# A change to a kernel

A Trainium2 kernel in raw Bass. Each change is traced through the code before it is run; then its result is given, and at the end why.

## The inputs

From the reference program:

~~~python
kernel_name = 'mk_dlrm_tower_d1_rec_r8_f699b3'
~~~

The reference program's inputs, by name, type and shape:

~~~text
dense_ctx: float32 [2048, 16]
ids: int32 [2048, 27]
tbl_0: float32 [125000, 128]
tbl_1: float32 [12500, 128]
tbl_2: float32 [12500, 128]
tbl_3: float32 [1000, 128]
tbl_4: float32 [12500, 128]
tbl_5: float32 [1000, 128]
tbl_6: float32 [12500, 128]
tbl_7: float32 [1000, 128]
tbl_8: float32 [1000, 128]
tbl_9: float32 [12500, 128]
tbl_10: float32 [1250, 128]
tbl_11: float32 [1000, 128]
tbl_12: float32 [12500, 128]
tbl_13: float32 [1000, 128]
tbl_14: float32 [1000, 128]
tbl_15: float32 [1000, 128]
tbl_16: float32 [1250, 128]
tbl_17: float32 [12500, 128]
tbl_18: float32 [1250, 128]
tbl_19: float32 [12500, 128]
tbl_20: float32 [12500, 128]
tbl_21: float32 [1250, 128]
tbl_22: float32 [1000, 128]
tbl_23: float32 [1000, 128]
tbl_24: float32 [1000, 128]
tbl_25: float32 [1000, 128]
tbl_26: float32 [1000, 128]
W_top1: float32 [367, 512]
b_top1: float32 [512]
W_top2: float32 [512, 256]
b_top2: float32 [256]
W_top3: float32 [256, 1]
~~~

## The kernel

This version passes the check below.

~~~python
from contextlib import ExitStack
import numpy as np
import concourse.bass as bass
from concourse import mybir
F32 = mybir.dt.float32
F32R = mybir.dt.float32r
I32 = mybir.dt.int32
ALU = mybir.AluOpType
ACT = mybir.ActivationFunctionType
P = 128
BATCH = 2048
NF = 27
DIM = 128
DENSE = 16
HID1, HID2 = 512, 256
M1, M2 = HID1 // P, HID2 // P
TILES = 2
PAIR = TILES * P
PAIRS = BATCH // PAIR
LAST = PAIRS - 1
VOCAB_ONEHOT = 1000
ROWS = 125
ROWS_PER = VOCAB_ONEHOT // ROWS
ONEHOT = [3, 5, 7, 8, 11, 13, 14, 15, 22, 23, 26]
GATHERED = [f for f in range(NF) if f not in ONEHOT]
NG, NO = len(GATHERED), len(ONEHOT)
SLOT_FEATURE = GATHERED + ONEHOT
ONEHOT_RING = 3
SETS = [list(range(NO // 2)), list(range(NO // 2, NO))]
HELD = max(len(features) for features in SETS)
LOOKUPS = [(0, 0, 2), (1, 0, 1), (1, 1, 2), (0, 2, 2), (1, 3, 2), (0, 4, 2), (1, 5, 2), (0, 6, 2), (1, 7, 1)]
IDS_SLOTS = 5
EMB_BANKS = 3
TURNS_A_BANK = 4
TURN_BANKS = -(-NG // TURNS_A_BANK)
def list_lookups():
    out, pieces = [], 0
    for group, p0, pairs in LOOKUPS:
        for k in SETS[group]:
            out.append((p0, k, p0, pairs, pieces))
            pieces += pairs
    return out
LOOKUP_LIST = list_lookups()
def list_banks():
    out = []
    for p in range(PAIRS):
        looks = [("look", i) for i, lookup in enumerate(LOOKUP_LIST) if lookup[0] == p]
        turns = [[("turn", p * TILES + t, n) for n in range(TURN_BANKS)] for t in range(TILES)]
        cut = len(looks) * 3 // 5
        end = len(looks) - 1 if p == 0 else len(looks)
        out += looks[:cut] + turns[0] + looks[cut:end] + turns[1] + looks[end:]
    return out
BANK_LIST = list_banks()
BANK_INDEX = {bank: i for i, bank in enumerate(BANK_LIST)}
HALVES, ABREAST = 2, 2
QUARTERS = HALVES * ABREAST
GROUPS = P // QUARTERS
GRAM_COLS = ABREAST * NF
HALF_ROWS = P // HALVES
GRAM_PART = HALF_ROWS + GRAM_COLS
GROUPS_A_BANK = 8
GRAM_BANKS = 2
TILE_GRAMS = GROUPS // GROUPS_A_BANK
PAIR_GRAMS = TILES * TILE_GRAMS
RUN = TILES * GROUPS
SHIFTS = 14
FIRSTS = NF - 1
STEP_FIRSTS = (9, 9, 8)
STEPS = len(STEP_FIRSTS)
DENSE_PART = 0
DENSE_AT = 32
STORE_ROWS = 32
PAD = STORE_ROWS - NF
DRAM_ROWS = NF + 2 * PAD
MLP_CHUNKS = M1 + TILES
LAST_CHUNKS = M1 + 1
STAGES = 4
NQ = P
QUAD = 1
DENSE_COLUMN = (STEPS - 1) * P + DENSE_PART
def product_place(first, shift):
    step = min(first // STEP_FIRSTS[0], STEPS - 1)
    place = (shift - 1) * STEP_FIRSTS[step] + first - step * STEP_FIRSTS[0]
    if step == STEPS - 1:
        place += DENSE
    return step, place
def folded_pairs():
    seen, out = set(), []
    for first in range(FIRSTS):
        for shift in range(1, SHIFTS + 1):
            row, other = divmod(first * NF + first + shift, NF)
            pair = frozenset((row, other))
            if pair in seen:
                continue
            seen.add(pair)
            step, place = product_place(first, shift)
            slot = row if place >= row else row - NF
            out.append((step * P + place - slot, slot, other))
    assert len(out) == NF * (NF - 1) // 2
    return out
def build(nc, dense_t, ids_rows, ids_onehot, gathered_tables, onehot_tables, w1, w2, w3, b1, b2, out):
    with ExitStack() as ctx:
        def sb(name, shape, dt=F32):
            return ctx.enter_context(nc.sbuf_tensor(name, shape, dt))
        def sem(name):
            return ctx.enter_context(nc.semaphore(name))
        def bank(name):
            return ctx.enter_context(nc.psum_tensor(name, [P, 512], F32))
        idx = sb("idx", [P, PAIRS, TILES * NG], I32)
        ids_b = sb("ids_b", [P, IDS_SLOTS, TILES * PAIR], I32)
        rows = sb("rows", [P, TILES, NG, DIM])
        emb = sb("emb", [P, TILES, P, NF])
        gram = sb("gram", [P, ABREAST, NF, RUN])
        z = sb("z", [P, STEPS, PAIR])
        table_hi = sb("table_hi", [P, NO, ROWS_PER, DIM], F32R)
        table_lo = sb("table_lo", [P, NO, ROWS_PER, DIM], F32R)
        onehot = sb("onehot", [P, ONEHOT_RING, ROWS_PER * PAIR], F32R)
        ident = sb("ident", [P, P])
        w1_sb = sb("w1_sb", [P, STEPS, HID1])
        w2_sb = sb("w2_sb", [P, M1, HID2])
        columns = sb("columns", [P, M2 + M1 + M2])
        w3_sb = columns[:, 0:M2]
        b1_sb = columns[:, M2:M2 + M1]
        b2_sb = columns[:, M2 + M1:]
        rows23 = sb("rows23", [P, 2, HID2])
        b2_row, w3_row = rows23[:, 0, :], rows23[:, 1, :]
        dense = sb("dense", [P, 2, PAIR])
        held = sb("held", [P, HELD, PAIR])
        h1 = sb("h1", [P, M1, PAIR])
        y = sb("y", [P, 2, TILES])
        row_id_i = z[:, STEPS - 1, 0:ROWS_PER].bitcast(I32)
        products = nc.dram_tensor("products", (2, DRAM_ROWS, NF, QUARTERS, RUN), F32)
        last_products = nc.dram_tensor("last_products", (TILES, DRAM_ROWS, NF, QUARTERS, GROUPS), F32)
        part = ROWS_PER * DIM
        gram_flat = gram[:, :, :, :].rearrange("p s j g -> p (s j g)")
        stages = [gram_flat[0:ROWS, k * part:(k + 1) * part] for k in range(STAGES - 1)]
        stages.append(h1[0:ROWS, :, :].rearrange("p m b -> p (m b)"))
        first_ids_i = rows23[0:NO, :, :].rearrange("k p b -> k (p b)").bitcast(I32)
        first_ids = z[0:NO, 0:2, :].rearrange("k p b -> k (p b)")
        emb_ps = [bank(f"emb_ps{i}") for i in range(EMB_BANKS)]
        gram_ps = [bank(f"gram_ps{i}") for i in range(GRAM_BANKS)]
        mlp_ps = [bank(f"mlp_ps{i}") for i in range(2)]
        row_id = bank("row_id")
        spread_ps = mlp_ps
        HALF_TABLE = part // GRAM_BANKS
        idx_loaded = [sem(f"idx_loaded{i}") for i in range(2)]
        ids_first = sem("ids_first")
        ids_first_f = sem("ids_first_f")
        ids_spread = sem("ids_spread")
        ids_loaded = [sem(f"ids_loaded{i}") for i in range(IDS_SLOTS)]
        table_loaded = [sem(f"table_loaded{i}") for i in range(NO)]
        weights_loaded = sem("weights_loaded")
        dense_loaded = [sem(f"dense_loaded{i}") for i in range(2)]
        dense_placed = sem("dense_placed")
        held_taken = sem("held_taken")
        held_placed = sem("held_placed")
        gathered = [[sem(f"gathered{t}_{i}") for i in range(TURN_BANKS)] for t in range(TILES)]
        ident_steps = sem("ident_steps")
        table_rounded = sem("table_rounded")
        table_shown = sem("table_shown")
        table_split = sem("table_split")
        numbered = sem("numbered")
        onehot_ready = sem("onehot_ready")
        onehot_read = sem("onehot_read")
        turned = sem("turned")
        emb_taken = sem("emb_taken")
        gram_full = sem("gram_full")
        gram_taken = sem("gram_taken")
        products_out = sem("products_out")
        z_loaded = sem("z_loaded")
        last_z_loaded = [sem(f"last_z_loaded{t}") for t in range(TILES)]
        last_products_out = [sem(f"last_products_out{t}") for t in range(TILES)]
        mlp_full = sem("mlp_full")
        mlp_taken = sem("mlp_taken")
        columns_loaded = sem("columns_loaded")
        rows_spread = sem("rows_spread")
        rows_placed = sem("rows_placed")
        biased = sem("biased")
        scored = sem("scored")
        y_stored = [sem(f"y_stored{i}") for i in range(2)]
        Z_LOADS = STEPS
        TABLE_PARTS = ((0, 120), (120, ROWS))
        def step_places(step):
            first = DENSE if step == STEPS - 1 else 0
            return first, first + STEP_FIRSTS[step] * SHIFTS
        def stored_rows(q):
            half, s = divmod(q, ABREAST)
            row = half * HALF_ROWS + s * NF
            pad = PAD if q == QUARTERS - 1 else 0
            return row - pad, row - pad + STORE_ROWS, PAD - pad
        def turn_bank(n):
            return n * TURNS_A_BANK, min(TURNS_A_BANK, NG - n * TURNS_A_BANK)
        def turns_before(p, t, n=0):
            return (p * TILES + t) * TURN_BANKS + n
        def pieces_by(i):
            return LOOKUP_LIST[i][4] + LOOKUP_LIST[i][3]
        def tile_end(p, t):
            last = BANK_INDEX[("turn", p * TILES + t, TURN_BANKS - 1)]
            looks = [BANK_INDEX[("look", i)] for i, lookup in enumerate(LOOKUP_LIST) if lookup[0] == p]
            return max([last] + looks) + 1
        def store_position(engine, t, q):
            row, end, to = stored_rows(q)
            engine.dma_start(last_products[t, to:to + STORE_ROWS, :, q, :],
                             gram[row:end, q % ABREAST, :, t * GROUPS:(t + 1) * GROUPS]
                             ).then_inc(last_products_out[t], 16)
        block = ctx.enter_context(nc.Block())
        @block.sync
        def _(sp):
            def load_ids(i):
                _, k, p0, pairs, _ = LOOKUP_LIST[i]
                if i - NO >= IDS_SLOTS:
                    sp.wait_ge(onehot_ready, pieces_by(i - IDS_SLOTS))
                slot = (i - NO) % IDS_SLOTS
                width = pairs * PAIR
                sp.dma_start(ids_b[:, slot, 0:width], ids_onehot[k:k + 1, p0 * PAIR:p0 * PAIR + width]
                             .rearrange("k b -> (k b)").partition_broadcast(P)).then_inc(ids_loaded[slot], 16)
            def lookups_of(p):
                return [i for i, lookup in enumerate(LOOKUP_LIST) if lookup[0] == p]
            def load_dense(p):
                if p >= 2:
                    sp.wait_ge(dense_placed, p - 1)
                sp.dma_start(dense[DENSE_AT:DENSE_AT + DENSE, p % 2, :], dense_t[:, p * PAIR:(p + 1) * PAIR]
                             ).then_inc(dense_loaded[p % 2], 16)
            def load_table(n):
                if n >= STAGES:
                    sp.wait_ge(table_split, (n - STAGES + 1) * GRAM_BANKS)
                table = onehot_tables[n].rearrange("(p j) d -> p (j d)", j=ROWS_PER)
                for p0, p1 in TABLE_PARTS:
                    sp.dma_start(stages[n % STAGES][p0:p1, :], table[p0:p1, :]).then_inc(table_loaded[n], 16)
            def store_products(p):
                sp.wait_ge(gram_taken, (p + 1) * PAIR_GRAMS)
                for q in range(QUARTERS):
                    row, end, to = stored_rows(q)
                    sp.dma_start(products[p % 2, to:to + STORE_ROWS, :, q, :], gram[row:end, q % ABREAST, :, :]
                                 ).then_inc(products_out, 16)
            def entries(p, step):
                first = step * STEP_FIRSTS[0]
                offset = ((p % 2 * DRAM_ROWS + PAD) * NF + first * (NF + 1) + 1) * PAIR
                return bass.AP(products, offset, [[PAIR, SHIFTS], [(NF + 1) * PAIR, STEP_FIRSTS[step]], [1, PAIR]])
            def store_tile(t):
                sp.wait_ge(gram_taken, LAST * PAIR_GRAMS + (t + 1) * TILE_GRAMS)
                for q in range(QUARTERS if t == 0 else QUARTERS // 2):
                    store_position(sp, t, q)
            def tile_entries(t, step):
                first = step * STEP_FIRSTS[0]
                offset = ((t * DRAM_ROWS + PAD) * NF + first * (NF + 1) + 1) * P
                return bass.AP(last_products, offset, [[P, SHIFTS], [(NF + 1) * P, STEP_FIRSTS[step]], [1, P]])
            def load_tile_z(t):
                sp.wait_ge(mlp_full, (LAST - 1) * MLP_CHUNKS + M1)
                sp.wait_ge(last_products_out[t], QUARTERS * 16)
                c0 = t * P
                for step in range(STEPS):
                    first, end = step_places(step)
                    sp.dma_start(z[first:end, step, c0:c0 + P], tile_entries(t, step)).then_inc(last_z_loaded[t], 16)
            def load_z(p):
                if p > 0:
                    sp.wait_ge(mlp_full, (p - 1) * MLP_CHUNKS + M1)
                sp.wait_ge(products_out, (p + 1) * QUARTERS * 16)
                for step in range(STEPS):
                    first, end = step_places(step)
                    sp.dma_start(z[first:end, step, :], entries(p, step)).then_inc(z_loaded, 16)
            def store_y(p):
                sp.wait_ge(scored, (p + 1) * TILES)
                sp.dma_start(out[p * PAIR:(p + 1) * PAIR, :].rearrange("(s t) o -> s (t o)", t=TILES), y[:, p % 2, :]
                             ).then_inc(y_stored[p % 2], 16)
            def store_tile_y(t):
                sp.wait_ge(scored, LAST * TILES + t + 1)
                first = LAST * PAIR + t * P
                sp.dma_start(out[first:first + P, :], y[:, LAST % 2, t:t + 1]).then_inc(y_stored[LAST % 2], 16)
            sp.dma_start(idx[:, 0, :], ids_rows[0, :, :]).then_inc(idx_loaded[0], 16)
            sp.dma_start(first_ids_i, ids_onehot[:, 0:2 * PAIR]).then_inc(ids_first, 16)
            for n in range(NO):
                load_table(n)
                if n == STAGES - 1:
                    for dst, src in ((w3_sb, w3), (b1_sb, b1), (b2_sb, b2)):
                        sp.dma_start(dst, src).then_inc(columns_loaded, 16)
            sp.dma_start(idx[:, 1:PAIRS, :], ids_rows[1:PAIRS, :, :].rearrange("a p f -> p a f")
                         ).then_inc(idx_loaded[1], 16)
            for dst, src in ((w1_sb[:], w1), (w2_sb[:], w2)):
                sp.dma_start(dst, src).then_inc(weights_loaded, 16)
            load_dense(0)
            load_dense(1)
            for i in lookups_of(1)[:IDS_SLOTS]:
                load_ids(i)
            for p in range(PAIRS):
                if p > 0:
                    for i in lookups_of(p)[IDS_SLOTS:]:
                        load_ids(i)
                    store_products(p - 1)
                    load_z(p - 1)
                    if p + 1 < PAIRS:
                        load_dense(p + 1)
                if 0 < p < LAST:
                    for i in lookups_of(p + 1)[:IDS_SLOTS]:
                        load_ids(i)
                if 0 < p < PAIRS - 1:
                    store_y(p - 1)
            store_tile(0)
            load_tile_z(0)
            store_y(LAST - 1)
            store_tile(1)
            load_tile_z(1)
            for t in range(TILES):
                store_tile_y(t)
            for par in range(2):
                sp.wait_ge(y_stored[par], 16 * (PAIRS // 2 + (TILES - 1 if par == LAST % 2 else 0)))
        @block.gpsimd
        def _(pool):
            nc.gpsimd.memset(ident[:], 0.0).then_inc(ident_steps, 1)
            nc.gpsimd.iota(row_id_i[:], pattern=[[1, ROWS_PER]], base=0,
                           channel_multiplier=ROWS_PER).then_inc(ident_steps, 1)
            pool.wait_ge(ident_steps, 2)
            nc.gpsimd.affine_select(out=ident[:], in_=ident[:], compare_op=ALU.not_equal, fill=1.0,
                                    base=0, pattern=[[-1, P]], channel_multiplier=1).then_inc(ident_steps, 1)
            def lookups_done(p, n):
                looks = [i for i, lookup in enumerate(LOOKUP_LIST) if lookup[0] == p]
                pool.wait_ge(onehot_read, pieces_by(looks[:n][-1] if n else looks[-1]))
            def keep_back(p, t, f):
                n = f // TURNS_A_BANK
                if p > 0 and f % TURNS_A_BANK == 0:
                    pool.wait_ge(turned, turns_before(p - 1, t, n + 1))
                if p == 0:
                    if (t, f) == (0, 12):
                        lookups_done(0, 1)
                    elif (t, f) == (1, 0):
                        lookups_done(0, 2)
                    elif (t, f) == (1, 8):
                        lookups_done(0, 3)
                elif p == 1:
                    if (t, f) == (0, 8):
                        lookups_done(0, NO - 2)
                    elif (t, f) == (1, 0):
                        pool.wait_ge(gram_full, TILE_GRAMS)
                    elif (t, f) == (1, 8):
                        lookups_done(1, 2)
                elif t == 0:
                    chunk = (p - 2) * MLP_CHUNKS
                    grams = (p - 1) * PAIR_GRAMS
                    if f == 0:
                        lookups_done(p - 1, 0)
                    elif f == 2:
                        pool.wait_ge(mlp_full, chunk + M1 // 2)
                    elif f == 4:
                        pool.wait_ge(mlp_full, chunk + M1)
                    elif f == 6:
                        pool.wait_ge(turned, turns_before(p, 0))
                    elif f == 8:
                        pool.wait_ge(mlp_full, chunk + M1 + TILES)
                    elif f == 10:
                        pool.wait_ge(gram_full, grams + TILE_GRAMS // 2)
                    elif f == 12:
                        pool.wait_ge(gram_full, grams + TILE_GRAMS)
                    elif f == 14:
                        pool.wait_ge(gram_full, grams + TILE_GRAMS + TILE_GRAMS // 2)
                elif f == 0:
                    pool.wait_ge(gram_full, p * PAIR_GRAMS)
                elif f == 4:
                    lookups_done(p, 1)
                elif f == 6:
                    lookups_done(p, 2)
                elif f == 8:
                    lookups_done(p, 3)
                elif f == 10:
                    pool.wait_ge(turned, turns_before(p, 1))
                elif f == 12:
                    lookups_done(p, 4)
                elif f == 14:
                    lookups_done(p, 5)
            for p in range(PAIRS):
                if p < 2:
                    pool.wait_ge(idx_loaded[p], 16)
                for t in range(TILES):
                    for n in range(TURN_BANKS):
                        first, size = turn_bank(n)
                        for f in range(first, first + size):
                            if f % 2 == 0:
                                keep_back(p, t, f)
                            col = t * NG + f
                            pool.indirect_dma_start(
                                out=rows[:, t, f, :], out_offset=None, in_=gathered_tables[f],
                                in_offset=bass.IndirectOffsetOnAxis(ap=idx[:, p, col:col + 1], axis=0),
                            ).then_inc(gathered[t][n], 16)
        @block.tensor
        def _(pe):
            def free_emb_bank(bank):
                b = BANK_INDEX[bank]
                if b >= EMB_BANKS:
                    pe.wait_ge(emb_taken, b - EMB_BANKS + 1)
                return emb_ps[b % EMB_BANKS]
            def look_up(i):
                _, k, p0, pairs, piece = LOOKUP_LIST[i]
                ps = free_emb_bank(("look", i))
                if i < NO:
                    pe.wait_ge(table_split, (k + 1) * GRAM_BANKS)
                chunks = ROWS_PER // pairs
                width = pairs * PAIR
                for part in range(pairs):
                    pe.wait_ge(onehot_ready, piece + part + 1)
                    columns = onehot[0:ROWS, (piece + part) % ONEHOT_RING, :].rearrange("p (j b) -> p j b", b=width)
                    for c in range(chunks):
                        j = part * chunks + c
                        nc.tensor.matmul(ps[:, 0:width], table_hi[0:ROWS, k, j, :], columns[:, c, :],
                                         start=j == 0, stop=False)
                        last = nc.tensor.matmul(ps[:, 0:width], table_lo[0:ROWS, k, j, :], columns[:, c, :],
                                                start=False, stop=j == ROWS_PER - 1)
                    last.then_inc(onehot_read, 1)
            def turn(p, t):
                for n in range(TURN_BANKS):
                    ps = free_emb_bank(("turn", p * TILES + t, n))
                    first, size = turn_bank(n)
                    pe.wait_ge(gathered[t][n], (p + 1) * 16 * size)
                    for f in range(size):
                        last = nc.tensor.transpose(ps[:, f * P:(f + 1) * P], rows[:, t, first + f, :], ident[:])
                    last.then_inc(turned, 1)
            def gram_products(p, t):
                pe.wait_ge(emb_taken, tile_end(p, t))
                for i in range(TILE_GRAMS):
                    a = p * PAIR_GRAMS + t * TILE_GRAMS + i
                    if a >= GRAM_BANKS:
                        pe.wait_ge(gram_taken, a - GRAM_BANKS + 1)
                    ps = gram_ps[a % GRAM_BANKS]
                    for b in range(GROUPS_A_BANK):
                        group = i * GROUPS_A_BANK + b
                        for half in range(HALVES):
                            first = group * QUARTERS + half * ABREAST
                            samples = emb[:, t, first:first + ABREAST, :].rearrange("d s f -> d (s f)")
                            last = nc.tensor.matmul(
                                ps[half * HALF_ROWS:half * HALF_ROWS + GRAM_COLS, b * GRAM_COLS:(b + 1) * GRAM_COLS],
                                samples, samples, start=True, stop=True)
                    last.then_inc(gram_full, 1)
            def layer1(p, t0, c0, c1):
                pe.wait_ge(dense_placed, p + 1)
                for m in range(M1):
                    if m >= 2:
                        pe.wait_ge(mlp_taken, (p + t0) * M1 + m - 1)
                    elif p + t0 > 0:
                        pe.wait_ge(scored, p * TILES + 1 if t0 else (p - 1) * TILES + m + 1)
                    ps = mlp_ps[m % 2]
                    for s in range(STEPS):
                        k = P if s == STEPS - 1 else STEP_FIRSTS[s] * SHIFTS
                        last = nc.tensor.matmul(ps[:, 0:c1 - c0], w1_sb[0:k, s, m * P:(m + 1) * P], z[0:k, s, c0:c1],
                                                start=s == 0, stop=s == STEPS - 1)
                    last.then_inc(mlp_full, 1)
            def layer2(p, t0, t1):
                pe.wait_ge(mlp_taken, (p + t0) * M1 + M1)
                for t in range(t0, t1):
                    for k in range(M1):
                        last = nc.tensor.matmul(mlp_ps[t][:, 0:HID2], h1[:, k, t * P:(t + 1) * P], w2_sb[:, k, :],
                                                start=k == 0, stop=k == M1 - 1)
                    last.then_inc(mlp_full, 1)
            def spread_rows():
                pe.wait_ge(columns_loaded, 3 * 16)
                for n, column in enumerate((b2_sb, w3_sb)):
                    for m in range(M2):
                        c0 = n * HID2 + m * P
                        last = nc.tensor.matmul(mlp_ps[0][:, c0:c0 + P], column[:, m:m + 1].broadcast_to([P, P]),
                                                ident[:], start=True, stop=True)
                last.then_inc(rows_spread, 1)
            def spread_ids(k):
                width = LOOKUP_LIST[k][3] * PAIR
                nc.tensor.matmul(spread_ps[k % len(spread_ps)][0:ROWS, 0:width],
                                 ident[0:NO, k:k + 1].broadcast_to([NO, ROWS]), first_ids[:, 0:width],
                                 start=True, stop=True).then_inc(ids_spread, 1)
            pe.wait_ge(ident_steps, 3)
            pe.wait_ge(ids_first_f, 1)
            for k in range(len(spread_ps)):
                spread_ids(k)
            for p in range(PAIRS):
                looks = [i for i, lookup in enumerate(LOOKUP_LIST) if lookup[0] == p]
                for i in looks:
                    if i == looks[len(looks) * 3 // 5]:
                        turn(p, 0)
                    if p == 0 and i == looks[-1]:
                        turn(p, 1)
                    look_up(i)
                    if i + len(spread_ps) < NO:
                        spread_ids(i + len(spread_ps))
                if p == LAST:
                    gram_products(p, 0)
                if p > 0:
                    if p == 1:
                        pe.wait_ge(weights_loaded, 2 * 16)
                        pe.wait_ge(rows_placed, 1)
                    pe.wait_ge(z_loaded, p * Z_LOADS * 16)
                    layer1(p - 1, 0, 0, PAIR)
                if 0 < p < LAST:
                    turn(p, 1)
                if p > 0:
                    layer2(p - 1, 0, TILES)
                else:
                    spread_rows()
                if p < LAST:
                    gram_products(p, 0)
                if p == LAST:
                    turn(p, 1)
                gram_products(p, 1)
            for t in range(TILES):
                pe.wait_ge(last_z_loaded[t], Z_LOADS * 16)
                layer1(LAST, t, t * P, (t + 1) * P)
                layer2(LAST, t, t + 1)
        @block.vector
        def _(dve):
            def make_onehot(i, part):
                _, k, p0, pairs, piece = LOOKUP_LIST[i]
                width = pairs * PAIR
                chunks = ROWS_PER // pairs
                if i < NO:
                    dve.wait_ge(ids_spread, k + 1)
                    ids, row = spread_ps[k % len(spread_ps)][0:ROWS, 0:width], row_id_i
                else:
                    slot = (i - NO) % IDS_SLOTS
                    dve.wait_ge(ids_loaded[slot], ((i - NO) // IDS_SLOTS + 1) * 16)
                    ids, row = ids_b[0:ROWS, slot, 0:width], row_id
                seq = piece + part
                if seq >= ONEHOT_RING:
                    dve.wait_ge(onehot_read, seq - ONEHOT_RING + 1)
                operands = [ids.unsqueeze(1).broadcast_to([ROWS, chunks, width]),
                            row[0:ROWS, part * chunks:(part + 1) * chunks].unsqueeze(2).broadcast_to(
                                [ROWS, chunks, width])]
                if i < NO:
                    operands.reverse()
                nc.vector.tensor_tensor(
                    onehot[0:ROWS, seq % ONEHOT_RING, :].rearrange("p (j b) -> p j b", b=width),
                    *operands, ALU.is_equal).then_inc(onehot_ready, 1)
            dve.wait_ge(ids_first, 16)
            nc.vector.tensor_copy(first_ids, first_ids_i).then_inc(ids_first_f, 1)
            dve.wait_ge(ident_steps, 2)
            nc.vector.tensor_copy(row_id[:, 0:ROWS_PER], row_id_i[:]).then_inc(numbered, 1)
            dve.wait_ge(numbered, 1)
            for n in range(NO):
                make_onehot(n, 0)
                dve.wait_ge(table_loaded[n], 16 * len(TABLE_PARTS))
                for i in range(GRAM_BANKS):
                    dve.wait_ge(table_shown, n * GRAM_BANKS + i + 1)
                    c0 = i * HALF_TABLE
                    nc.vector.tensor_tensor(
                        table_lo[0:ROWS, n, :, :].rearrange("p j d -> p (j d)")[:, c0:c0 + HALF_TABLE],
                        stages[n % STAGES][:, c0:c0 + HALF_TABLE], gram_ps[i][0:ROWS, 0:HALF_TABLE],
                        ALU.subtract).then_inc(table_split, 1)
                for part in range(1, LOOKUP_LIST[n][3]):
                    make_onehot(n, part)
            def score(p, t):
                n = p * TILES + t
                chunk = LAST * MLP_CHUNKS + t * LAST_CHUNKS if p == LAST else p * MLP_CHUNKS + t
                dve.wait_ge(mlp_full, chunk + M1 + 1)
                ps = mlp_ps[t][:, 0:HID2]
                nc.vector.tensor_tensor(ps, ps, b2_row, ALU.add).then_inc(biased, 1)
                dve.wait_ge(biased, n + 1)
                if p >= 2:
                    dve.wait_ge(y_stored[p % 2], p // 2 * 16)
                nc.vector.scalar_tensor_tensor(ps, ps, 0.0, w3_row, ALU.max, ALU.mult,
                                               accum_out=y[:, p % 2, t:t + 1]).then_inc(scored, 1)
            dve.wait_ge(rows_placed, 1)
            for p in range(1, PAIRS):
                pieces = [(i, part) for i, lookup in enumerate(LOOKUP_LIST) if lookup[0] == p
                          for part in range(lookup[3])]
                for i, part in pieces[:ONEHOT_RING]:
                    make_onehot(i, part)
                if p >= 2:
                    for t in range(TILES):
                        score(p - 2, t)
                for i, part in pieces[ONEHOT_RING:]:
                    make_onehot(i, part)
            for p in (LAST - 1, LAST):
                for t in range(TILES):
                    score(p, t)
        @block.scalar
        def _(act):
            def round_table(n):
                act.wait_ge(table_loaded[n], 16 * len(TABLE_PARTS))
                rounded = table_hi[0:ROWS, n, :, :].rearrange("p j d -> p (j d)")
                nc.scalar.copy(rounded, stages[n % STAGES]).then_inc(table_rounded, 1)
            def show_table(n):
                rounded = table_hi[0:ROWS, n, :, :].rearrange("p j d -> p (j d)")
                act.wait_ge(table_rounded, n + 1)
                for i in range(GRAM_BANKS):
                    if n > 0:
                        act.wait_ge(table_split, (n - 1) * GRAM_BANKS + i + 1)
                    c0 = i * HALF_TABLE
                    nc.scalar.copy(gram_ps[i][0:ROWS, 0:HALF_TABLE], rounded[:, c0:c0 + HALF_TABLE].bitcast(F32)
                                   ).then_inc(table_shown, 1)
            def take_lookup(i):
                _, k, _, pairs, _ = LOOKUP_LIST[i]
                act.wait_ge(onehot_read, pieces_by(i))
                ps = emb_ps[BANK_INDEX[("look", i)] % EMB_BANKS]
                if pairs == 2:
                    nc.scalar.copy(held[:, k if k < len(SETS[0]) else k - len(SETS[0]), :], ps[:, PAIR:2 * PAIR]).then_inc(held_taken, 1)
                nc.scalar.copy(emb[:, :, :, NG + k], ps[:, 0:PAIR].rearrange("d (t b) -> d t b", t=TILES)
                               ).then_inc(emb_taken, 1)
            def place_held(p):
                for n, (group, p0, pairs) in enumerate(LOOKUPS):
                    if p0 == p - 1 and pairs == 2:
                        act.wait_ge(held_taken, sum((pairs - 1) * len(SETS[g]) for g, _, pairs in LOOKUPS[:n + 1]))
                        slot, size = NG + SETS[group][0], len(SETS[group])
                        nc.scalar.copy(emb[:, :, :, slot:slot + size].rearrange("d t b f -> d (t b) f"),
                                       held[:, 0:size, :].rearrange("d f b -> d b f")).then_inc(held_placed, 1)
                        act.wait_ge(held_placed, sum(pairs - 1 for _, _, pairs in LOOKUPS[:n + 1]))
            def take_turned(p, t):
                for n in range(TURN_BANKS):
                    act.wait_ge(turned, turns_before(p, t, n + 1))
                    first, size = turn_bank(n)
                    ps = emb_ps[BANK_INDEX[("turn", p * TILES + t, n)] % EMB_BANKS]
                    nc.scalar.copy(emb[:, t, :, first:first + size],
                                   ps[:, 0:size * P].rearrange("d (f b) -> d b f", f=size)).then_inc(emb_taken, 1)
            def take_gram(p, t):
                if t == 0 and p > 0:
                    act.wait_ge(products_out, p * QUARTERS * 16)
                for i in range(TILE_GRAMS):
                    a = p * PAIR_GRAMS + t * TILE_GRAMS + i
                    act.wait_ge(gram_full, a + 1)
                    g0 = t * GROUPS + i * GROUPS_A_BANK
                    nc.scalar.copy(
                        gram[0:GRAM_PART, :, :, g0:g0 + GROUPS_A_BANK].rearrange("r s j g -> r (s j) g"),
                        gram_ps[a % GRAM_BANKS][0:GRAM_PART, 0:GROUPS_A_BANK * GRAM_COLS].rearrange(
                            "r (g c) -> r c g", c=GRAM_COLS)).then_inc(gram_taken, 1)
            def take_layer1(chunk, c0, c1):
                for m in range(M1):
                    act.wait_ge(mlp_full, chunk + m + 1)
                    columns_in = mlp_ps[m % 2][:, 0:c1 - c0]
                    if c1 - c0 == PAIR:
                        samples = columns_in.rearrange("p (r t g) -> p t g r", r=QUARTERS // TILES, t=TILES)
                        placed = h1[:, m, :].rearrange("p (t g r) -> p t g r", t=TILES, r=QUARTERS // TILES)
                    else:
                        samples = columns_in.rearrange("p (q g) -> p g q", q=QUARTERS)
                        placed = h1[:, m, c0:c1].rearrange("p (g q) -> p g q", q=QUARTERS)
                    nc.scalar.activation(placed, samples, ACT.Relu, bias=b1_sb[:, m:m + 1]).then_inc(mlp_taken, 1)
            def place_dense(p):
                act.wait_ge(dense_loaded[p % 2], (p // 2 + 1) * 16)
                spans = [(0, PAIR)] if p < LAST else [(t * P, (t + 1) * P) for t in range(TILES)]
                for c0, c1 in spans:
                    last = nc.scalar.copy(
                        z[DENSE_PART:DENSE_PART + DENSE, STEPS - 1, c0:c1].rearrange("d (q g) -> d q g", q=QUARTERS),
                        dense[DENSE_AT:DENSE_AT + DENSE, p % 2, c0:c1].rearrange("d (g q) -> d q g", q=QUARTERS))
                last.then_inc(dense_placed, 1)
            ahead = EMB_BANKS + 1
            for n in range(ahead):
                round_table(n)
                if n < 2:
                    show_table(n)
            for p in range(PAIRS):
                place_held(p)
                looks = [i for i, lookup in enumerate(LOOKUP_LIST) if lookup[0] == p]
                for i in looks:
                    if i == looks[len(looks) * 3 // 5]:
                        take_turned(p, 0)
                    if p == 0 and i == looks[-1]:
                        take_turned(p, 1)
                    take_lookup(i)
                    if i + 2 < NO:
                        show_table(i + 2)
                    if i + ahead < NO:
                        round_table(i + ahead)
                if p == LAST:
                    take_gram(p, 0)
                chunk = (p - 1) * MLP_CHUNKS
                if p > 0:
                    take_layer1(chunk, 0, PAIR)
                place_dense(p)
                if 0 < p < LAST:
                    take_turned(p, 1)
                if p == 0:
                    act.wait_ge(rows_spread, 1)
                    nc.scalar.copy(rows23[:, :, :].rearrange("p n h -> p (n h)"), mlp_ps[0][:, :]
                                   ).then_inc(rows_placed, 1)
                if p == 0:
                    act.wait_ge(table_split, NO * GRAM_BANKS)
                if p < LAST:
                    take_gram(p, 0)
                if p == LAST:
                    take_turned(p, 1)
                take_gram(p, 1)
            act.wait_ge(gram_taken, PAIRS * PAIR_GRAMS)
            for q in range(QUARTERS // 2, QUARTERS):
                store_position(act, TILES - 1, q)
            for t in range(TILES):
                take_layer1(LAST * MLP_CHUNKS + t * LAST_CHUNKS, t * P, (t + 1) * P)
def layer1_layout(w):
    laid = np.zeros((STEPS, P, HID1), w.dtype)
    for c, row, other in folded_pairs():
        i, j = sorted((SLOT_FEATURE[row], SLOT_FEATURE[other]))
        n = i * NF - i * (i + 1) // 2 + (j - i - 1)
        laid[c // NQ, (c % NQ) * QUAD + row] = w[n]
    q = DENSE_COLUMN % NQ
    laid[DENSE_COLUMN // NQ, q * QUAD:q * QUAD + DENSE] = w[NF * (NF - 1) // 2:]
    return laid.transpose(1, 0, 2)
def kernel(**inputs):
    import concourse.bacc as bacc
    from concourse.bass_utils import run_bass_kernel_spmd
    a = {k: np.asarray(v) for k, v in inputs.items()}
    ids = a["ids"]
    nc = bacc.Bacc("TRN2", target_bir_lowering=False, num_devices=1)
    arrays = {}
    def dram(name, array):
        arrays[name] = np.ascontiguousarray(array)
        return nc.dram_tensor(name, arrays[name].shape, mybir.dt.from_np(arrays[name].dtype),
                              kind="ExternalInput").ap()
    out = nc.dram_tensor("out", (BATCH, 1), F32, kind="ExternalOutput").ap()
    build(
        nc,
        dram("dense_t", a["dense_ctx"].T),
        dram("ids_rows", ids[:, GATHERED].reshape(PAIRS, TILES, P, NG).transpose(0, 2, 1, 3)
             .reshape(PAIRS, P, TILES * NG)),
        dram("ids_onehot", ids[:, ONEHOT].T),
        [dram(f"tbl_{f}_rows", a[f"tbl_{f}"]) for f in GATHERED],
        [dram(f"tbl_{f}_rows", a[f"tbl_{f}"]) for f in ONEHOT],
        dram("w1", layer1_layout(a["W_top1"])),
        dram("w2", a["W_top2"].reshape(M1, P, HID2).transpose(1, 0, 2)),
        dram("w3", a["W_top3"].reshape(M2, P).T),
        dram("b1", a["b_top1"].reshape(M1, P).T),
        dram("b2", a["b_top2"].reshape(M2, P).T),
        out,
    )
    r = run_bass_kernel_spmd(nc, [arrays], core_ids=[0])
    return r.results[0]["out"]
~~~

## The check

Each version is built for the chip and then run in the instruction-level simulator with its race detector on. The run must end, and the outputs must be finite and agree with the reference within bounds. A version can fail by a data race, a semaphore race, a deadlock, NaN or inf, wrong values, a read of memory that it has not written, or a refusal by the build. The simulator fills memory that was never written with NaN and refuses most reads of bytes that still belong to an earlier tile.

## Change 1, to the kernel above

~~~diff
--- before.py
+++ after.py
@@ -41,14 +41,20 @@
             pieces += pairs
     return out
 LOOKUP_LIST = list_lookups()
+def cycle_lookups(p):
+    return [i for i, lookup in enumerate(LOOKUP_LIST) if lookup[0] == p]
+def turns_ahead(p, at):
+    banks = [(t, n) for t in range(TILES if p == 0 else 1) for n in range(TURN_BANKS)]
+    n = at - (len(cycle_lookups(p)) - len(banks))
+    return banks[n:n + 1] if n >= 0 else []
 def list_banks():
     out = []
     for p in range(PAIRS):
-        looks = [("look", i) for i, lookup in enumerate(LOOKUP_LIST) if lookup[0] == p]
-        turns = [[("turn", p * TILES + t, n) for n in range(TURN_BANKS)] for t in range(TILES)]
-        cut = len(looks) * 3 // 5
-        end = len(looks) - 1 if p == 0 else len(looks)
-        out += looks[:cut] + turns[0] + looks[cut:end] + turns[1] + looks[end:]
+        for at, i in enumerate(cycle_lookups(p)):
+            out += [("turn", p * TILES + t, n) for t, n in turns_ahead(p, at)]
+            out.append(("look", i))
+        if p > 0:
+            out += [("turn", p * TILES + 1, n) for n in range(TURN_BANKS)]
     return out
 BANK_LIST = list_banks()
 BANK_INDEX = {bank: i for i, bank in enumerate(BANK_LIST)}
@@ -404,14 +410,13 @@
                         last = nc.tensor.matmul(ps[:, 0:width], table_lo[0:ROWS, k, j, :], columns[:, c, :],
                                                 start=False, stop=j == ROWS_PER - 1)
                     last.then_inc(onehot_read, 1)
-            def turn(p, t):
-                for n in range(TURN_BANKS):
-                    ps = free_emb_bank(("turn", p * TILES + t, n))
-                    first, size = turn_bank(n)
-                    pe.wait_ge(gathered[t][n], (p + 1) * 16 * size)
-                    for f in range(size):
-                        last = nc.tensor.transpose(ps[:, f * P:(f + 1) * P], rows[:, t, first + f, :], ident[:])
-                    last.then_inc(turned, 1)
+            def turn(p, t, n):
+                ps = free_emb_bank(("turn", p * TILES + t, n))
+                first, size = turn_bank(n)
+                pe.wait_ge(gathered[t][n], (p + 1) * 16 * size)
+                for f in range(size):
+                    last = nc.tensor.transpose(ps[:, f * P:(f + 1) * P], rows[:, t, first + f, :], ident[:])
+                last.then_inc(turned, 1)
             def gram_products(p, t):
                 pe.wait_ge(emb_taken, tile_end(p, t))
                 for i in range(TILE_GRAMS):
@@ -428,19 +433,18 @@
                                 ps[half * HALF_ROWS:half * HALF_ROWS + GRAM_COLS, b * GRAM_COLS:(b + 1) * GRAM_COLS],
                                 samples, samples, start=True, stop=True)
                     last.then_inc(gram_full, 1)
-            def layer1(p, t0, c0, c1):
+            def layer1(p, t0, m, c0, c1):
                 pe.wait_ge(dense_placed, p + 1)
-                for m in range(M1):
-                    if m >= 2:
-                        pe.wait_ge(mlp_taken, (p + t0) * M1 + m - 1)
-                    elif p + t0 > 0:
-                        pe.wait_ge(scored, p * TILES + 1 if t0 else (p - 1) * TILES + m + 1)
-                    ps = mlp_ps[m % 2]
-                    for s in range(STEPS):
-                        k = P if s == STEPS - 1 else STEP_FIRSTS[s] * SHIFTS
-                        last = nc.tensor.matmul(ps[:, 0:c1 - c0], w1_sb[0:k, s, m * P:(m + 1) * P], z[0:k, s, c0:c1],
-                                                start=s == 0, stop=s == STEPS - 1)
-                    last.then_inc(mlp_full, 1)
+                if m >= 2:
+                    pe.wait_ge(mlp_taken, (p + t0) * M1 + m - 1)
+                elif p + t0 > 0:
+                    pe.wait_ge(scored, p * TILES + 1 if t0 else (p - 1) * TILES + m + 1)
+                ps = mlp_ps[m % 2]
+                for s in range(STEPS):
+                    k = P if s == STEPS - 1 else STEP_FIRSTS[s] * SHIFTS
+                    last = nc.tensor.matmul(ps[:, 0:c1 - c0], w1_sb[0:k, s, m * P:(m + 1) * P], z[0:k, s, c0:c1],
+                                            start=s == 0, stop=s == STEPS - 1)
+                last.then_inc(mlp_full, 1)
             def layer2(p, t0, t1):
                 pe.wait_ge(mlp_taken, (p + t0) * M1 + M1)
                 for t in range(t0, t1):
@@ -466,12 +470,9 @@
             for k in range(len(spread_ps)):
                 spread_ids(k)
             for p in range(PAIRS):
-                looks = [i for i, lookup in enumerate(LOOKUP_LIST) if lookup[0] == p]
-                for i in looks:
-                    if i == looks[len(looks) * 3 // 5]:
-                        turn(p, 0)
-                    if p == 0 and i == looks[-1]:
-                        turn(p, 1)
+                for at, i in enumerate(cycle_lookups(p)):
+                    for t, n in turns_ahead(p, at):
+                        turn(p, t, n)
                     look_up(i)
                     if i + len(spread_ps) < NO:
                         spread_ids(i + len(spread_ps))
@@ -482,21 +483,23 @@
                         pe.wait_ge(weights_loaded, 2 * 16)
                         pe.wait_ge(rows_placed, 1)
                     pe.wait_ge(z_loaded, p * Z_LOADS * 16)
-                    layer1(p - 1, 0, 0, PAIR)
-                if 0 < p < LAST:
-                    turn(p, 1)
+                    for m in range(M1):
+                        layer1(p - 1, 0, m, 0, PAIR)
+                        if p < LAST or m < TURN_BANKS - 1:
+                            turn(p, 1, m)
+                if p < LAST:
+                    gram_products(p, 0)
                 if p > 0:
                     layer2(p - 1, 0, TILES)
                 else:
                     spread_rows()
-                if p < LAST:
-                    gram_products(p, 0)
                 if p == LAST:
-                    turn(p, 1)
+                    turn(p, 1, TURN_BANKS - 1)
                 gram_products(p, 1)
             for t in range(TILES):
                 pe.wait_ge(last_z_loaded[t], Z_LOADS * 16)
-                layer1(LAST, t, t * P, (t + 1) * P)
+                for m in range(M1):
+                    layer1(LAST, t, m, t * P, (t + 1) * P)
                 layer2(LAST, t, t + 1)
         @block.vector
         def _(dve):
@@ -595,13 +598,12 @@
                         nc.scalar.copy(emb[:, :, :, slot:slot + size].rearrange("d t b f -> d (t b) f"),
                                        held[:, 0:size, :].rearrange("d f b -> d b f")).then_inc(held_placed, 1)
                         act.wait_ge(held_placed, sum(pairs - 1 for _, _, pairs in LOOKUPS[:n + 1]))
-            def take_turned(p, t):
-                for n in range(TURN_BANKS):
-                    act.wait_ge(turned, turns_before(p, t, n + 1))
-                    first, size = turn_bank(n)
-                    ps = emb_ps[BANK_INDEX[("turn", p * TILES + t, n)] % EMB_BANKS]
-                    nc.scalar.copy(emb[:, t, :, first:first + size],
-                                   ps[:, 0:size * P].rearrange("d (f b) -> d b f", f=size)).then_inc(emb_taken, 1)
+            def take_turned(p, t, n):
+                act.wait_ge(turned, turns_before(p, t, n + 1))
+                first, size = turn_bank(n)
+                ps = emb_ps[BANK_INDEX[("turn", p * TILES + t, n)] % EMB_BANKS]
+                nc.scalar.copy(emb[:, t, :, first:first + size],
+                               ps[:, 0:size * P].rearrange("d (f b) -> d b f", f=size)).then_inc(emb_taken, 1)
             def take_gram(p, t):
                 if t == 0 and p > 0:
                     act.wait_ge(products_out, p * QUARTERS * 16)
@@ -613,17 +615,16 @@
                         gram[0:GRAM_PART, :, :, g0:g0 + GROUPS_A_BANK].rearrange("r s j g -> r (s j) g"),
                         gram_ps[a % GRAM_BANKS][0:GRAM_PART, 0:GROUPS_A_BANK * GRAM_COLS].rearrange(
                             "r (g c) -> r c g", c=GRAM_COLS)).then_inc(gram_taken, 1)
-            def take_layer1(chunk, c0, c1):
-                for m in range(M1):
-                    act.wait_ge(mlp_full, chunk + m + 1)
-                    columns_in = mlp_ps[m % 2][:, 0:c1 - c0]
-                    if c1 - c0 == PAIR:
-                        samples = columns_in.rearrange("p (r t g) -> p t g r", r=QUARTERS // TILES, t=TILES)
-                        placed = h1[:, m, :].rearrange("p (t g r) -> p t g r", t=TILES, r=QUARTERS // TILES)
-                    else:
-                        samples = columns_in.rearrange("p (q g) -> p g q", q=QUARTERS)
-                        placed = h1[:, m, c0:c1].rearrange("p (g q) -> p g q", q=QUARTERS)
-                    nc.scalar.activation(placed, samples, ACT.Relu, bias=b1_sb[:, m:m + 1]).then_inc(mlp_taken, 1)
+            def take_layer1(chunk, m, c0, c1):
+                act.wait_ge(mlp_full, chunk + m + 1)
+                columns_in = mlp_ps[m % 2][:, 0:c1 - c0]
+                if c1 - c0 == PAIR:
+                    samples = columns_in.rearrange("p (r t g) -> p t g r", r=QUARTERS // TILES, t=TILES)
+                    placed = h1[:, m, :].rearrange("p (t g r) -> p t g r", t=TILES, r=QUARTERS // TILES)
+                else:
+                    samples = columns_in.rearrange("p (q g) -> p g q", q=QUARTERS)
+                    placed = h1[:, m, c0:c1].rearrange("p (g q) -> p g q", q=QUARTERS)
+                nc.scalar.activation(placed, samples, ACT.Relu, bias=b1_sb[:, m:m + 1]).then_inc(mlp_taken, 1)
             def place_dense(p):
                 act.wait_ge(dense_loaded[p % 2], (p // 2 + 1) * 16)
                 spans = [(0, PAIR)] if p < LAST else [(t * P, (t + 1) * P) for t in range(TILES)]
@@ -639,12 +640,9 @@
                     show_table(n)
             for p in range(PAIRS):
                 place_held(p)
-                looks = [i for i, lookup in enumerate(LOOKUP_LIST) if lookup[0] == p]
-                for i in looks:
-                    if i == looks[len(looks) * 3 // 5]:
-                        take_turned(p, 0)
-                    if p == 0 and i == looks[-1]:
-                        take_turned(p, 1)
+                for at, i in enumerate(cycle_lookups(p)):
+                    for t, n in turns_ahead(p, at):
+                        take_turned(p, t, n)
                     take_lookup(i)
                     if i + 2 < NO:
                         show_table(i + 2)
@@ -654,10 +652,11 @@
                     take_gram(p, 0)
                 chunk = (p - 1) * MLP_CHUNKS
                 if p > 0:
-                    take_layer1(chunk, 0, PAIR)
+                    for m in range(M1):
+                        take_layer1(chunk, m, 0, PAIR)
+                        if p < LAST or m < TURN_BANKS - 1:
+                            take_turned(p, 1, m)
                 place_dense(p)
-                if 0 < p < LAST:
-                    take_turned(p, 1)
                 if p == 0:
                     act.wait_ge(rows_spread, 1)
                     nc.scalar.copy(rows23[:, :, :].rearrange("p n h -> p (n h)"), mlp_ps[0][:, :]
@@ -667,13 +666,14 @@
                 if p < LAST:
                     take_gram(p, 0)
                 if p == LAST:
-                    take_turned(p, 1)
+                    take_turned(p, 1, TURN_BANKS - 1)
                 take_gram(p, 1)
             act.wait_ge(gram_taken, PAIRS * PAIR_GRAMS)
             for q in range(QUARTERS // 2, QUARTERS):
                 store_position(act, TILES - 1, q)
             for t in range(TILES):
-                take_layer1(LAST * MLP_CHUNKS + t * LAST_CHUNKS, t * P, (t + 1) * P)
+                for m in range(M1):
+                    take_layer1(LAST * MLP_CHUNKS + t * LAST_CHUNKS, m, t * P, (t + 1) * P)
 def layer1_layout(w):
     laid = np.zeros((STEPS, P, HID1), w.dtype)
     for c, row, other in folded_pairs():
~~~

### Trace

1. Diff in order.
- `list_banks`: new helpers `cycle_lookups` and `turns_ahead`. The emb bank order now puts one turn bank before each of the last lookups of a cycle.
- PE `turn(p, t, n)`: one turn bank per call (`emb_ps`, `gathered`, `turned`).
- PE `layer1(p, t0, m, c0, c1)`: one output chunk per call (`mlp_ps`, `mlp_full`).
- PE lookup loop: calls `turns_ahead`.
- PE cycle body: layer-1 chunks alternate with `turn(p, 1, m)`. `gram_products(p, 0)` moves above `layer2` / `spread_rows`.
- PE tail: a loop over m.
- ACT `take_turned(p, t, n)`, `take_layer1(chunk, m, ...)`, lookup loop, cycle body and tail: the same splitting.

2. Constants. NO = 11, NG = 16, `TURN_BANKS` = 4, M1 = 4, TILES = 2, PAIRS = 8, LAST = 7. GROUPS = 32, so `TILE_GRAMS` = 4 and `PAIR_GRAMS` = 8. Lookups per cycle: 11, 6, 5, 6, 5, 6, 5, 6.

3. `turns_ahead`. For p = 0 there are 8 banks and n = at - 3, so at = 3..10 yields (0,0)..(0,3), (1,0)..(1,3). For p = 1 (6 lookups) n = at - 2, so at = 2..5 gives four banks. For p = 2 (5 lookups) n = at - 1, so at = 1..4. Each turn appears once, and no bank is missed.

4. Do the PE, ACT and `BANK_LIST` orders agree? For p = 0 all three read L0 L1 L2 T00 L3 T01 L4 T02 L5 T03 L6 T10 L7 T11 L8 T12 L9 T13 L10. For p > 0 the tile-1 turns follow the lookups: PE issues `turn(p, 1, m)` for m = 0..3, ACT takes them in that order, and at p = 7 the fourth comes later on both. `free_emb_bank` waits for `emb_taken` of b - 2, and ACT increments in list order, so the count names the right bank. This agrees.

5. Can the lookups of p = 0 stall? The first turn, T00, needs `gathered[0][0]` at 64. Pool waits on `lookups_done(0, 1)` at (0, 12), `(0, 2)` at (1, 0) and `(0, 3)` at (1, 8); these are lookups 0, 1 and 2, all issued on PE before T00. DVE for table n needs `table_shown`; ACT shows table i + 2 after taking lookup i, so lookup 3 needs table 3, shown after lookup 1. `look_up(10)` waits `table_split` at 22, and DVE reaches that without anything later on PE. The lookup section of cycle 0 finishes.

6. Now the rest of cycle 0 on PE. p = 0 is neither LAST nor above 0, so the order is now:
`if p < LAST: gram_products(p, 0)`, then `else: spread_rows()`, then `gram_products(p, 1)`.
Before the change `spread_rows()` came first. The question is whether ACT drains the gram banks before it needs `rows_spread`.

7. `gram_products(0, 0)` first waits `emb_taken` at `tile_end(0, 0)`. The last look of cycle 0 has index 18, so this is 19; ACT gives 19 after `take_lookup(10)`. Then, by hand:
- i = 0, a = 0: no `gram_taken` wait; writes `gram_ps[0]`; `gram_full` = 1.
- i = 1, a = 1: no wait; writes `gram_ps[1]`; `gram_full` = 2.
- i = 2, a = 2: `pe.wait_ge(gram_taken, a - GRAM_BANKS + 1)` asks for `gram_taken` >= 1.
PE stops at this wait, and the matmuls after it, `spread_rows` included, are not issued.

8. ACT in cycle 0 after its last lookup: no `take_gram` at p = 0 in the `p == LAST` branch, no layer 1. Then `place_dense(0)`, which needs only `dense_loaded[0]`. Then the unchanged lines:
`act.wait_ge(rows_spread, 1)`, the copy into `rows23` with `rows_placed`, `act.wait_ge(table_split, NO * GRAM_BANKS)`, and only then `take_gram(p, 0)`.
`gram_taken` is incremented only in `take_gram`, and its first call stands below the `rows_spread` wait.

9. Who else raises `rows_spread`? Only `last.then_inc(rows_spread, 1)` at the end of `spread_rows`, on PE, below `gram_products(0, 0)`. So PE waits for ACT's first `gram_taken`, and ACT waits for PE's `rows_spread`. Each increment sits behind the other's wait on an engine's own instruction stream. The Trainium skill's overview page has each engine run its own stream and synchronize only through semaphores, so neither wait can be passed by other means. TensorE's reorder window covers only LDWEIGHTS, not a blocked stream of matmuls. The cycle does not depend on timing.

10. Could the other engines have met a fault before this? DVE, after the tables, waits `rows_placed`, which ACT never raises. Pool in p = 1 stops at (1, 0) on `gram_full` >= 4, with `gram_full` at 2. SP waits in `store_products(0)` for `gram_taken` >= 8, or earlier on onehot progress. All of them block without touching shared bytes wrongly.
Is `gram_ps[0]` safe when PE writes it early? ACT and DVE used it for the table split; PE's `look_up(10)` waited `table_split` at 22, and DVE's subtract had waited `table_shown` for each bank, so both earlier users are done.
Gathers for p = 1 into `rows` wait `turned` at `turns_before(0, t, n + 1)`, and `turned` rises in that same order. Closed by the `keep_back` line.

11. Remaining places, briefly. For 1 <= p < 7 PE runs layer 1 and turns, then `gram_products(p, 0)`, then `layer2`. ACT takes all four chunks, turns, dense, then grams, with no wait on `layer2` between, so the cycle of step 9 belongs to p = 0 alone. `layer2` waits `mlp_taken` at 4p, raised earlier on ACT. DVE's `score` comes a cycle later and is fed by `mlp_full` in an unchanged count order. At p = 7 both engines do m = 0..2 inside and bank 3 later; consistent.

12. Weighing. The bank reordering and the splits hold. The one fault is certain on every schedule: in cycle 0 PE waits at a = 2 for `gram_taken` >= 1 while ACT waits for `rows_spread` >= 1. Nothing wrong is met earlier, and no output is written before the stop. The forecast is that the run stops with instructions waiting on each other.

Verdict before the run: it deadlocks (chance of passing: 2 in 100).

### Result

The version deadlocked.

~~~text
DeadlockException: Deadlock detected!
simulate(): machine quiescent with 41 timeline(s) still parked — deadlock:
  Core 0: ACT waits for PE, PE waits for ACT.
  Core 0: ACT is stuck at I-4450 (TensorCopy, kernel.py:662): rows_spread (Sem155) is 0 and must be >= 
~~~

## Trying a fix

Steps 7 to 9 found this fault. The message's stuck `TensorCopy`, with `rows_spread` at 0, is ACT's copy into `rows23`; its cut-off bound is 1 in the code. The repair tried here issues `spread_rows()` before `gram_products(0, 0)`, leaving later cycles' `layer2` where the change put it.

~~~diff
--- before.py
+++ after.py
@@ -488,10 +488,10 @@
                         if p < LAST or m < TURN_BANKS - 1:
                             turn(p, 1, m)
+                if p == 0:
+                    spread_rows()
                 if p < LAST:
                     gram_products(p, 0)
                 if p > 0:
                     layer2(p - 1, 0, TILES)
-                else:
-                    spread_rows()
                 if p == LAST:
                     turn(p, 1, TURN_BANKS - 1)
~~~

`spread_rows` again needs only the loaded columns and a free `mlp_ps[0]`, whose last reader `look_up(10)` covers through `onehot_ready`. ACT can then place the rows and reach `take_gram(0, 0)`, which frees the gram banks. No semaphore total changes. Later cycles now run for the first time: their emb bank order, interleaved layer-1 chunks and gathers could hide a fault, but both engines' orders agree and Pool's waits look back far enough. A pass is likely. Chance of passing: 91 in 100.

The patched version passed the check.

The pass confirms that cycle 0 now ends and that the later cycles, reached for the first time, hold in the simulator; the patched version was not run on a chip. The patch cures the fault. It gives up the new order only in cycle 0, where the gram products again follow `spread_rows()`. ACT could be mended instead, with the `table_split` wait and `take_gram(0, 0)` above the `rows_spread` wait; that was not run.

## Why change 1 failed

Two engines stop for good when each waits for an increment that stands behind the other's wait in its own stream. The rule comes from the code, together with the Trainium skill's architecture page: engines run separate instruction streams and synchronize through semaphores. The unchanged ACT lines were safe in the first passing kernel because `spread_rows()` stood before `gram_products(0, 0)`.

A chip would likely hang too (not run): the skill's hang page lists unsatisfiable semaphore waits as a cause.

The trace in hindsight. The forecast was right. Steps 6 to 9 decide it, and they hold. The result confirms ACT's half of the cycle; the exact wait on PE's half rests on the code. Step 10 left SP's stop open: it comes earlier, at `load_ids(16)`, which asks for `onehot_ready` >= 18 while DVE, parked on `rows_placed`, has made 16 pieces. The patched version's pass supports steps 4, 5 and 11 in the simulator, since it keeps the reordered banks and the splits.

To carry over. When work on one engine is moved above a step that signals another engine, find every wait in that work, and check that the engine which ends the wait reaches its increment without first needing that signal. Where the wait is for a free bank, count how many banks the work fills before it waits; work that never waits for the other engine, directly or through a third engine, cannot close the cycle. Trace the first loop trip separately where its branch differs.
